# A change to a kernel

A Trainium2 kernel in raw Bass. Each change is traced through the code before it is run; then its result is given, and at the end why.

## The inputs

From the reference program:

~~~python
kernel_name = 'mk_perceiver_d2_seqx_r8_70aa50'
~~~

The reference program's inputs, by name, type and shape:

~~~text
x: float32 [2, 128, 256]
ctx_2048: float32 [2, 2048, 256]
L0_xattn_Wq: float32 [256, 2048]
L0_xattn_Wk: float32 [256, 2048]
L0_xattn_Wv: float32 [256, 2048]
L0_xattn_Wo: float32 [2048, 256]
L0_attn_W_in: float32 [256, 768]
L0_attn_b_in: float32 [768]
L0_attn_W_out: float32 [256, 256]
L0_attn_b_out: float32 [256]
L0_attn_gamma: float32 [256]
L0_attn_beta: float32 [256]
L0_ffn_gate_w: float32 [8, 256]
L0_ffn_expert_w: float32 [8, 256, 256]
L0_ffn_expert_b: float32 [8, 256]
L1_xattn_Wq: float32 [256, 256]
L1_xattn_bq: float32 [256]
L1_xattn_Wkv: float32 [256, 512]
L1_xattn_bkv: float32 [512]
L1_xattn_Wp: float32 [256, 256]
L1_xattn_bp: float32 [256]
L1_ffn_w_gate: float32 [1024, 256]
L1_ffn_w_up: float32 [1024, 256]
L1_ffn_w_down: float32 [256, 1024]
~~~

## The kernel

This version passes the check below. Parts that the changes do not touch are left out, as marked.

~~~python
from collections import defaultdict
from contextlib import ExitStack
from itertools import chain
import numpy as np
import concourse.bass as bass
from concourse import mybir
F32 = mybir.dt.float32
BF16 = mybir.dt.bfloat16
FP16 = mybir.dt.float16
FP8 = mybir.dt.float8e4
I32 = mybir.dt.int32
U32 = mybir.dt.uint32
# ... lines 13 to 15 left out
P = 128
B, S, D = 2, 128, 256
SKV = 2048
KD = D // P
KT = B * SKV // P
KTB = SKV // P
H0, HD0 = 16, 128
# ... lines 23 to 25 left out
E = 8
FF = 1024
NF = FF // P
SEG, DIL = 64, 2
MXB = 32
MX_SLICES = 8
MX_SLICE = 3 * D * FF // P // MX_SLICES
# ... lines 33 to 39 left out
UNITS = B * H0
# ... lines 41 to 44 left out
GROUP = 4
GROUPS = KTB // GROUP
LATE = 8
QUARTERS = 4
BLK = 512
# ... lines 50 to 63 left out
SEMAPHORES = """
# ... lines 65 to 71 left out
    kv k_biased v_biased v_abs k_steps k_rounded k_pool k_cut k_turned0 k_turned1 mx_steps mx_round mx_done mx_turned
    v_scale_pe v_scale_dve v_rounded_dve v_rounded_pool q_zeros
    mix_pe0 mix_act0 mix_dve0 mix_pool0 ex_pe0 ex_act0 ex_dve0 qu_pe0 qu_act0 qu_dve0
# ... lines 75 to 81 left out
CONSTANTS = steps("zeros ones minus_half ident ident16 ident_fp16 iota iota_f")
V_SCALE_PE = steps("turned inverse")
V_SCALE_DVE = steps("top clamp over diag0 diag1 inverse")
MIX_PE = steps("xT q k v a yT out")
MIX_ACT = (steps("xT k_norm v_norm yT"), steps("xT q k v k_norm v_norm yT out"))
MIX_DVE = (steps("q k v y added"), steps("y"))
MIX_POOL = (steps("gamma beta plus_norm plus_bias turn0 turn1 cos rotated product norms root unit"),
            steps("gamma beta plus_norm plus_bias q k v turn0 turn1 cos rotated product norms root unit added"))
EX_PE = steps("xT gate prod0 prod1 prod2 prod3 prod4 prod5 prod6 prod7 coefT bias")
EX_ACT = steps("xT exp coefT")
EX_DVE = steps("logits best gap where where_f plus_one first second coef0 coef1 coef a0 a1 a2 a3 a4 a5 a6 a7 bias")
QU_PE = steps("xT q qT")
QU_ACT = steps("xT qT0 qT1 qT2 qT3")
QU_DVE = steps("biased amax clamp inverse over up both0 both1")
AT_PE = steps("yT0 out0 yT1 out1")
AT_ACT = steps("yT0 out0 yT1 out1")
AT_DVE = steps("total0 over_total0 over_sum0 total1 over_total1 over_sum1 added1")
AT_POOL = steps("bias added0 added1")
DIL_PE = steps("own xT nat s0 s1 t0 t1 pv")
DIL_ACT = steps("xT nat0 nat1 exp0 exp1 t0 t1")
DIL_DVE = steps("parity apart0 apart1 top0 less0 top1 less1 den inv share over added")
FF_PE = steps("aT g0 u0 g1 u1 g2 u2 g3 u3 mT0 mT1 out")
FF_ACT = (steps("aT tanh0 up0 tanh1 up1 tanh2 up2 tanh3 up3 mT0 mT1"), steps("aT gate0 gate1 gate2 gate3 mT0 mT1"))
FF_POOL = (steps("a_unit a_scaled a_power a_back mid0 mid1 unit0 scaled0 mid2 power0 back0 mid3 unit1 scaled1 power1 back1"),
           steps("unit0"))
MX = steps("amax power scale top bottom up expo units cut")
BLOCKS = (steps("amax clamp over power rounded"), steps("amax clamp over power scaled rounded back"))
BY_POOL = 2
# ... lines 110 to 116 stand in the diff
MIX_WOVEN = "plus xT qkv0 qkv1+plus_q qkv2+plus_k plus_v turn turning squares product unit united a yT out added"
EX_WOVEN = "norm applied apply xT gate gap coef+prod0 prod1+add0 prod2+add1 prod3+add2 prod4+add3 prod5+add4 prod6+add5 " \
    "prod7+add6 coefT+add7 bias add8"
QU_WOVEN = "norm applied apply xT q both qT"
OUT_WOVEN = ("gather0 yT0 out0 added0", "gather1 yT1 out1 added1")
DIL_WOVEN = "norm apply own xT nat s0 s1+exp0 t0+exp1 t1+den pv"
FF_WOVEN = "norm applied units scaled round back aT g0 u0 g1+mid0 u1 g2+mid1 units0 u2+scaled0 g3+round0 u3+mid2 back0 mT0+mid3 "\
    "units1 scaled1 round1 back1 mT1 down"
QU_AT = dict(norm=(29, 1), apply=(29, 3), xT=(30, 1), q=(30, 3), both=(31, 0), qT=(31, 2))
def spread(ap, dim, n):
    ap = ap.unsqueeze(dim)
    shape = list(ap.shape)
    shape[dim] = n
    return ap.broadcast_to(shape)
def half_of(h, n):
    return slice(h * n // 2, (h + 1) * n // 2)
def flat(ap):
    names = "abcde"[:len(ap.shape) - 1]
    return ap if len(names) == 1 else ap.rearrange(f"p {' '.join(names)} -> p ({' '.join(names)})")
def slots(places):
    return {name: 4 * u + k for name, (u, k) in places.items()}
def woven(text, start):
    at, slot = {}, start
    for group in text.split():
# ... lines 141 to 164 left out
class Tiles:
    def __init__(self, nc, stack):
        def sb(name, shape, dt=F32):
            return stack.enter_context(nc.sbuf_tensor(name, shape, dt))
        self.psum = stack.enter_context(nc.psum_tensor("psum", [P, 8 * 512], F32))
        self.ident = sb("ident", [P, P])
# ... lines 171 to 186 left out
        self.v_abs = sb("v_abs", [P, D])
# ... lines 188 to 192 left out
        self.mx_T = first[:, 0:MX_TILES * P].bitcast(BF16).rearrange("p (n c) -> p n c", c=P)
        half = KD * E * D
# ... lines 195 to 198 left out
        self.expert_b = self.v_abs[0:E, :]
        self.gateT = sb("gateT", [P, KD, E])
        self.logits = sb("logits", [P, E])
# ... lines 202 to 204 left out
        self.iota_i = sb("iota_i", [P, E], I32)
        self.iota_f = sb("iota_f", [P, E])
        self.second = sb("second", [P, 1])
        self.first = sb("first", [P, 1])
        self.coef = sb("coef", [P, 2, E])
        self.coefT = sb("coefT", [E, P])
# ... lines 211 to 229 left out
        def sb(name, shape, dt=F32):
            return stack.enter_context(nc.sbuf_tensor(name, shape, dt))
# ... lines 232 to 242 left out
        self.u_parts = sb("u_parts", [P, 2, D], FP16)
        self.uT_parts = sb("uT_parts", [P, 2, KD, P], FP16)
        self.uT_sb = sb("uT_sb", [P, 2, KD, P])
        self.oT_sb = sb("oT_sb", [P, P])
        self.v_top = sb("v_top", [P, D])
        self.neg_max = sb("neg_max", [P, 2])
        self.row_sum = sb("row_sum", [P, UNITS])
        self.inv_sum = sb("inv_sum", [P, 1])
        self.wkv_land = flat(self.e_all)[:, 0:KD * 2 * D].rearrange("p (k n) -> p k n", k=KD)
        self.c_land = m.v_raw[:, KTB:KT, :]
        self.late_land = flat(m.cT[:, 1]).bitcast(F32).rearrange("p (t d) -> p t d", d=D)
class ContextTiles:
    def __init__(self, nc, stack):
        def sb(name, shape, dt=F32):
            return stack.enter_context(nc.sbuf_tensor(name, shape, dt))
        self.wkv = [sb(f"wkv{n}", [P, KD, 2 * D], FP16) for n in range(2)]
        self.bkv = sb("bkv", [P, 2 * D])
        self.k_tmp = sb("k_tmp", [P, D])
        self.k_amax = sb("k_amax", [P, H1])
        self.k_inv = sb("k_inv", [P, H1])
        self.k_int = sb("k_int", [P, 2, D], BF16)
        self.k_scale = sb("k_scale", [P, 2, H1])
        self.k_full = sb("k_full", [P, D])
        self.k_parts = sb("k_parts", [P, 2, H1, 2, HD1], FP16)
class SliceTiles:
    def __init__(self, nc, stack):
        def sb(name, shape, dt=F32):
            return stack.enter_context(nc.sbuf_tensor(name, shape, dt))
        self.land = [sb(f"mx_land{n}", [P, MX_SLICE]) for n in range(2)]
        self.tmp = sb("mx_tmp", [P, MX_SLICE])
        self.amax = sb("mx_amax", [P, MX_SLICE // MXB])
        self.lim = sb("mx_lim", [P, 2, MX_SLICE // MXB])
        self.mx_q = sb("mx_q", [P, MX_SLICE], BF16)
        self.inverse = sb("v_inverse", [P, KD])
        self.diagonals = sb("v_diagonals", [P, D])
class MixTiles:
    def __init__(self, nc, stack, b, turned=None):
        def sb(name, shape, dt=F32):
            return stack.enter_context(nc.sbuf_tensor(f"{name}{b}", shape, dt))
        self.xm = sb("xm", [P, D])
        self.qkv = sb("qkv", [P, 3 * D])
        self.turned = (sb("turned", [P, D]) if turned is None else turned).rearrange("p (a n) -> p a n", a=2)
class AheadTiles:
    def __init__(self, nc, stack, m):
        def sb(name, shape, dt=F32):
            return stack.enter_context(nc.sbuf_tensor(name, shape, dt))
        self.expert_wT = sb("expert_wT", [P, KD, E * D])
        self.wp1 = sb("wp1", [P, KD, D])
        self.bp1 = sb("bp1", [P, D])
        self.sets = sb("sets", [P, SETS])
        self.mask = self.sets[:, 0:OWN]
        self.pair = self.sets[:, OWN:OWN + P]
        self.row_mask = self.sets[:, OWN + P:OWN + P + DIL]
        self.blocks = self.sets[:, OWN + P + DIL:SETS - DIL]
        self.halves = self.sets[:, SETS - DIL:SETS]
class AttentionTiles:
    def __init__(self, nc, stack, m):
        def sb(name, shape, dt=F32):
            return stack.enter_context(nc.sbuf_tensor(name, shape, dt))
        self.att = sb("att", [P, B, D])
        self.taken = sb("taken", [P, 2, D])
        self.sums = sb("sums1", [P, UNITS, NC])
        self.total = sb("total", [P, UNITS])
# ... lines 306 to 309 left out
        def sb(name, shape, dt=F32):
            return stack.enter_context(nc.sbuf_tensor(name, shape, dt))
# ... lines 312 to 321 left out
class FeedTiles:
    def __init__(self, nc, stack, m):
        def sb(name, shape, dt=F32):
            return stack.enter_context(nc.sbuf_tensor(name, shape, dt))
        self.w_inT = m.mx_T[:, 0:2 * NF * KD, :].rearrange("p (i f k) c -> p i f k c", i=2, k=KD)
        self.w_outT = m.mx_T[:, 2 * NF * KD:, :].rearrange("p (n f) c -> p f n c", n=KD)
# ... lines 328 to 374 left out
def pe_turn_batch(pe, m, src, ps):
    for k in range(KD):
        ins = pe.transpose(ps[:, k * P:(k + 1) * P], src[:, k * P:(k + 1) * P], m.ident[:, :])
# ... lines 378 to 380 left out
        ins = pe.matmul(ps, m.xnT[:, k, b * P:(b + 1) * P], w[:, k, :], start=k == 0, stop=k == KD - 1)
    return ins
def sp_load(sp, m, c, d, s, t):
    c_dram = t["ctx_2048"].rearrange("b (k p) d -> p (b k) d", p=P)
    def context(n):
        tiles = slice(n * GROUP, (n + 1) * GROUP)
        sp.dma_start(c.c_land[:, tiles, :], c_dram[:, tiles, :]).then_inc(s[f"c_in{n}"], 16)
    def late(n):
        tiles = slice(n * LATE, (n + 1) * LATE)
        sp.dma_start(c.late_land[:, tiles, :], c_dram[:, KTB + n * LATE:KTB + (n + 1) * LATE, :]).then_inc(
# ... lines 391 to 416 left out
def sp_cross(sp, m, c, d, g, s, t):
    for u in range(UNITS + 2):
        if u + 3 < UNITS:
            sp.wait_ge(s["qk_mm"], u + 2)
            sp_load_query(sp, c, s, t, u + 3)
        if 4 <= u <= UNITS + 1:
            if u > 4:
                sp.wait_ge(s["head_out"], u - 4)
            sp_load_output(sp, c, s, t, u - 2)
        if 0 < u <= UNITS:
            v = u - 1
            if v > 1:
                sp.wait_ge(s["pv"], v - 1)
            sp.wait_ge(s["e_hi"], v + 1)
            sp.dma_start_transpose(c.eT[:, v % 2, 0], c.e_hi[:, :]).then_inc(s[f"hi_turned{v % 2}"], 16)
            sp.wait_ge(s["e_lo"], v + 1)
            sp.dma_start_transpose(c.eT[:, v % 2, 1], c.e_lo[:, :]).then_inc(s[f"lo_turned{v % 2}"], 16)
            sp_turn_values(sp, c, s, v - 2)
        if 0 < u <= H0:
            for kt in (2 * u - 2, 2 * u - 1):
                sp.wait_ge(s["k_cut"], kt + 1)
                sp.dma_start_transpose(m.kT[:, :, kt * P:(kt + 1) * P], flat(d.k_parts[:, kt % 2])).then_inc(
                    s[f"k_turned{kt % 2}"], 16)
        if 4 <= u < 4 + GROUPS:
            tiles = slice((u - 4) * GROUP, (u - 3) * GROUP)
            sp.wait_ge(s["late_hi"], 2)
            sp.wait_ge(s["late_lo"], 2)
# ... lines 444 to 461 stand in the diff
            weights = m.mix
            for n in ("W_in", "W_out"):
                sp.dma_start(weights[n], t["L0_attn_" + n].rearrange("(k p) n -> p k n", p=P)).then_inc(
                    s["mix_in"], 16)
            for n in ("b_in", "b_out", "gamma", "beta"):
                sp.dma_start(weights[n], t["L0_attn_" + n].partition_broadcast(P)).then_inc(s["mix_in"], 16)
            for n in ("rot_cos", "rot_sin"):
                sp.dma_start(weights[n], t[n]).then_inc(s["mix_in"], 16)
        if u == H0 + 4:
            sp.wait_ge(s["v_scale_pe"], V_SCALE_PE["turned"])
            sp.wait_ge(s["pv"], H0)
            sp.dma_start(m.gateT[:, :, :], t["gate_wT"].rearrange("(k p) e -> p k e", p=P)).then_inc(s["gate_in"], 16)
            sp.dma_start(m.expert_b[:, :], t["L0_ffn_expert_b"]).then_inc(s["gate_in"], 16)
            sp_load_experts(sp, m, s, t, 0)
        if u == H0 + 11:
            sp.wait_ge(s["ex_pe0"], EX_PE["prod3"])
            sp_load_experts(sp, m, s, t, 1)
        if u == H0 + 12:
            sp.wait_ge(s["ex_pe0"], EX_PE["prod7"])
            sp.dma_start(m.wq1[:, :, :], t["L1_xattn_Wq"].rearrange("(k p) n -> p k n", p=P)).then_inc(s["wq1_in"], 16)
            sp.dma_start(m.bq1[:, :], t["L1_xattn_bq"].partition_broadcast(P)).then_inc(s["wq1_in"], 16)
def sp_turn_values(sp, c, s, v):
    if 0 <= v < TURNED:
        if v > 0:
# ... lines 486 to 489 left out
def sp_load_slice(sp, g, s, t, n):
    sp.dma_start(g.land[n % 2][:, :], t["mx_weights"][:, n * MX_SLICE:(n + 1) * MX_SLICE]).then_inc(
        s[f"mx_in{n % 2}"], 16)
def sp_load_experts(sp, m, s, t, half):
    n = E // 2 * D
    sp.dma_start(m.expert_wT[:, :, :], t["expert_wT"].rearrange("(k p) n -> p k n", p=P)
                 [:, :, half * n:(half + 1) * n]).then_inc(s[f"expert_in{half}"], 16)
def pool_constants(pool, m, c, s):
    pool.memset(m.ident[:, :], 0.0).then_inc(s["constants"], 1)
# ... lines 499 to 501 left out
    pool.affine_select(out=m.ident[:, :], in_=m.ident[:, :], compare_op=ALU.not_equal, fill=1.0,
                       base=0, pattern=[[-1, P]], channel_multiplier=1).then_inc(s["constants"], 1)
    pool.wait_ge(s["constants"], CONSTANTS["ident"])
    pool.tensor_copy(m.ident16[:, :], m.ident[:, :]).then_inc(s["constants"], 1)
    pool.tensor_copy(m.ident_fp16[:, :], m.ident[:, :]).then_inc(s["constants"], 1)
    pool.iota(m.iota_i[:, :], [[1, E]], base=0, channel_multiplier=0).then_inc(s["constants"], 1)
# ... lines 508 to 511 left out
    for n in range(GROUPS):
        tiles = slice(n * GROUP, (n + 1) * GROUP)
        if n < BY_POOL:
            pool.wait_ge(s[f"c_in{n}"], 16)
            pool.tensor_copy(m.c_nat[:, 0, 0, tiles, :], c.c_land[:, tiles, :]).then_inc(s["c_hi_pool"], 1)
# ... lines 517 to 519 left out
        pool.tensor_tensor(m.c_nat[:, 0, 1, tiles, :], c.c_land[:, tiles, :], m.c_nat[:, 0, 0, tiles, :],
# ... lines 521 to 528 left out
def pool_cross(pool, m, c, d, g, s, side):
    full = d.k_full.rearrange("p (h d) -> p h d", h=H1)
    for u in range(UNITS + 3):
# ... lines 532 to 535 left out
                pool.wait_ge(s[f"u_turned{(w - 1) % 2}"], 16 * ((w - 1) // 2 + 1))
            pool.tensor_tensor(c.u_parts[:, 1, :], c.u_sb[:, :], c.u_parts[:, 0, :], ALU.subtract).then_inc(s["u_lo"], 1)
        side.upto(4 * u + 1)
        if u in (1, 2):
            tiles = slice((u - 1) * LATE, u * LATE)
            pool.wait_ge(s["late_hi"], u)
            pool.tensor_tensor(m.c_nat[:, 1, 1, tiles, :], c.late_land[:, tiles, :], m.c_nat[:, 1, 0, tiles, :],
                               ALU.subtract).then_inc(s["late_lo"], 1)
        for kt in (2 * u, 2 * u + 1) if u < H0 else ():
            ints = d.k_int[:, kt % 2, :].rearrange("p (h d) -> p h d", h=H1)
            scale = spread(d.k_scale[:, kt % 2, :], 2, HD1)
            hi, lo = (d.k_parts[:, kt % 2, :, n, :] for n in range(2))
            pool.wait_ge(s["k_rounded"], kt + 1)
            if kt > 1:
                pool.wait_ge(s[f"k_turned{kt % 2}"], 16 * (kt // 2))
            if kt > 0:
                pool.wait_ge(s["k_cut"], kt)
            pool.tensor_tensor(full, ints, scale, ALU.mult).then_inc(s["k_pool"], 1)
            pool.tensor_tensor(hi, ints, scale, ALU.mult).then_inc(s["k_pool"], 1)
            pool.wait_ge(s["k_pool"], 2 * kt + 2)
            pool.tensor_tensor(lo, full, hi, ALU.subtract).then_inc(s["k_cut"], 1)
            if kt % 2 == 0:
                pool_turned_values(pool, c, s, w)
        if u >= H0:
            pool_turned_values(pool, c, s, w)
# ... lines 561 to 568 stand in the diff
    b, at = u // H0, u % 2
    ps = m.bank(4)
    pe.wait_ge(s["xnT_out"], b + 1)
    pe.wait_ge(s[f"wqk_in{at}"], 32 * (u // 2 + 1))
    if u > 0:
        pe.wait_ge(s["qk_lo"], u)
    for k in range(KD):
        ins = pe.matmul(ps[:, 0:P], c.wq_h[:, at, k, :], m.xnT[:, k, b * P:(b + 1) * P], start=k == 0,
                        stop=k == KD - 1)
    ins.then_inc(s["q_mm"], 1)
def pe_fold_key(pe, m, c, s, u):
    ps = m.bank(4)
    pe.wait_ge(s["q_copied"], u + 1)
    for k in range(KD):
        ins = pe.matmul(ps[:, (k + 1) * P:(k + 2) * P], c.wk_h[:, u % 2, k * P:(k + 1) * P], c.qT[:, :],
                        start=True, stop=True)
    ins.then_inc(s["qk_mm"], 1)
def act_query(act, m, c, s, u):
    act.wait_ge(s["q_mm"], u + 1)
    if u > 0:
        act.wait_ge(s["qk_mm"], u)
    act.mul(c.qT[:, :], m.bank(4)[:, 0:P], float(UP / np.sqrt(HD0))).then_inc(s["q_copied"], 1)
def act_fold_key(act, m, c, s, u):
    act.wait_ge(s["qk_mm"], u + 1)
# ... lines 593 to 599 left out
def pe_setup(pe, m, c, s):
# ... lines 601 to 603 left out
    pe.wait_ge(s["constants"], CONSTANTS["ident"])
# ... lines 605 to 624 left out
def pe_turn_context(pe, m, c, s, h):
# ... lines 626 to 629 left out
    for j in range(2):
        for k in range(KD):
            ins = pe.transpose(ps[:, (j * KD + k) * P:(j * KD + k + 1) * P],
                               c.c_land[:, 2 * h + j, k * P:(k + 1) * P], m.ident[:, :])
# ... lines 634 to 642 left out
def act_setup(act, m, c, d, s):
# ... lines 644 to 650 left out
    def split(n):
        tiles = slice(n * GROUP, (n + 1) * GROUP)
        act.wait_ge(s[f"c_in{n}"], 16)
        act.copy(m.c_nat[:, 0, 0, tiles, :], c.c_land[:, tiles, :]).then_inc(s["c_hi_act"], 1)
# ... lines 655 to 697 left out
def pe_cross(pe, m, c, d, g, s, side):
    s_ps, kv_ps, o_ps, u_ps = m.bank(0, 4), m.bank(5), m.bank(6), m.bank(7)[:, 0:D]
# ... lines 700 to 712 left out
    def keys_values(kt):
# ... lines 714 to 719 left out
        for k in range(KD):
            for w_part, c_part in TERMS:
                ins = pe.matmul(kv_ps, m.cT[:, kt // KTB, c_part, kt % KTB, k, :], d.wkv[w_part][:, k, :],
# ... lines 723 to 741 left out
    def turn_values(w):
        pe.wait_ge(s["u_out"], w + 1)
        pe.wait_ge(s["added"], w)
        for k in range(KD):
            ins = pe.transpose(o_ps[:, k * P:(k + 1) * P], c.u_sb[:, k * P:(k + 1) * P], m.ident[:, :])
        ins.then_inc(s["uT"], 1)
    def value_product(w):
        if w > 0:
            pe.wait_ge(s["added"], w)
        pe.wait_ge(s[f"wvo_in{w % 3}"], 32 * (w // 3 + 1))
        for k in range(KD):
            ins = pe.matmul(o_ps[:, D:D + P], c.wv_h[:, w % 3, k, :], c.uT_sb[:, w % 2, k, :], start=k == 0,
                            stop=k == KD - 1)
        ins.then_inc(s["oT"], 1)
    def output_product(w):
        pe.wait_ge(s["oT_out"], w + 1)
        pe.matmul(o_ps[:, 0:D], c.oT_sb[:, :], c.wo_h[:, w % 3, :], start=True, stop=True).then_inc(s["head_out"], 1)
    for u in range(UNITS + 3):
        v = u - 2
        if 0 < u < UNITS:
            score(u)
        side.upto(4 * u)
        if u + 2 < UNITS:
            pe_query(pe, m, c, s, u + 2)
# ... lines 766 to 776 stand in the diff
        if 0 <= v < UNITS:
            attend(v, 0)
        drain(u, 0)
        side.upto(4 * u + 1)
        w, last = turned_due(u), last_due(u)
        if w is not None:
            pe.wait_ge(s["uT_out"], w + 1)
            value_product(w)
            if last is not None:
                output_product(w)
        if 0 <= v < UNITS:
            attend(v, 1)
        drain(u, 1)
        if last is not None:
            turn_values(last)
        side.upto(4 * u + 2)
        if u + 2 < UNITS:
            pe_fold_key(pe, m, c, s, u + 2)
        if 0 <= v < UNITS:
            attend(v, 2)
        drain(u, 2)
        side.upto(4 * u + 3)
        if last is not None:
            pe.wait_ge(s["uT_copied"], last - TURNED + 1)
            value_product(last)
        elif w is not None:
# ... lines 803 to 808 stand in the diff
        if last is not None:
            output_product(last)
def act_cross(act, m, c, s, side):
    s_ps, o_ps, u_ps = m.bank(0, 4), m.bank(6), m.bank(7)[:, 0:D]
    def turned_out(w):
        act.wait_ge(s["oT"], w + 1)
        if w > 0:
            act.wait_ge(s["head_out"], w)
        act.copy(c.oT_sb[:, :], o_ps[:, D:D + P]).then_inc(s["oT_out"], 1)
    for u in range(UNITS + 3):
        v, w, last = u - 2, turned_due(u), last_due(u)
        if u in (1, 2):
            tiles = slice((u - 1) * LATE, u * LATE)
            act.wait_ge(s[f"late_in{u - 1}"], 16)
            act.copy(m.c_nat[:, 1, 0, tiles, :], c.late_land[:, tiles, :]).then_inc(s["late_hi"], 1)
        side.upto(4 * u)
        if u + 2 < UNITS:
            act_query(act, m, c, s, u + 2)
        side.upto(4 * u + 1)
        if w is not None:
            turned_out(w)
        if u < UNITS:
            act.wait_ge(s["max"], u + 1)
            if u > 0:
                act.wait_ge(s["e_lo"], u)
# ... lines 834 to 849 left out
        if 0 <= v < UNITS:
# ... lines 851 to 854 left out
            elif v > TURNED:
# ... lines 856 to 863 left out
def dve_cross(dve, m, c, d, g, s, side):
    s_ps, kv_ps, o_ps = m.bank(0, 4), m.bank(5), m.bank(6)
# ... lines 866 to 873 left out
        dve.wait_ge(s["e_hi"], v + 1)
        if v > 0:
            dve.wait_ge(s[f"lo_turned{(v - 1) % 2}"], 16 * ((v - 1) // 2 + 1))
        dve.tensor_tensor(c.e_lo[:, :], c.e_all[:, :], c.e_hi[:, :], ALU.subtract).then_inc(s["e_lo"], 1)
    dve.wait_ge(s["bkv_in"], 16)
    for u in range(UNITS + 3):
        v, w, last = u - 2, turned_due(u), last_due(u)
        if 0 < u <= UNITS:
            remainder(u - 1)
        if u < UNITS:
            limit = c.neg_max[:, u % 2:u % 2 + 1]
            dve.wait_ge(s["scores"], u + 1)
            if u > 1:
                dve.wait_ge(s["exp"], u - 1)
            dve.tensor_reduce(limit, s_ps, AX.X, ALU.max, negate=True).then_inc(s["raw_max"], 1)
            dve.wait_ge(s["raw_max"], u + 1)
            dve.tensor_scalar(limit, limit, 1.0 / UP, float(np.log(E_UP)), ALU.mult, ALU.add).then_inc(s["max"], 1)
        if 0 <= v < UNITS:
            if v > 0:
                dve.wait_ge(s["u_out"], v)
            dve.wait_ge(s["exp"], v + 1)
            dve.reciprocal(c.inv_sum[:, :], c.row_sum[:, v:v + 1]).then_inc(s["inv_sum"], 1)
        if u < H0:
            dve_key_tile(dve, m, d, s, 2 * u)
# ... lines 898 to 910 stand in the diff
            add_output(w)
        if u < H0:
            dve_key_tile(dve, m, d, s, 2 * u + 1)
# ... lines 914 to 922 stand in the diff
        side.upto(4 * u + 3)
        for q in range(1, 4):
            drain(u, q)
        if last is not None:
            add_output(last)
def dve_key_tile(dve, m, d, s, kt):
    ps, v_tile = m.bank(5), m.v_raw[:, kt, :]
    heads = d.k_tmp.rearrange("p (h d) -> p h d", h=H1)
    dve.wait_ge(s["kv"], kt + 1)
    dve.scalar_tensor_tensor(v_tile, ps[:, D:2 * D], 1.0 / UP, d.bkv[:, D:2 * D], ALU.mult, ALU.add).then_inc(
        s["v_biased"], 1)
    if kt > 0:
        dve.wait_ge(s["k_rounded"], kt)
    dve.scalar_tensor_tensor(d.k_tmp[:, :], ps[:, 0:D], 1.0 / UP, d.bkv[:, 0:D], ALU.mult, ALU.add).then_inc(
        s["k_biased"], 1)
    dve.wait_ge(s["k_biased"], kt + 1)
    dve.tensor_reduce(d.k_amax[:, :], heads, AX.X, ALU.max, apply_absolute_value=True).then_inc(s["k_steps"], 1)
    dve.wait_ge(s["k_steps"], 4 * kt + 1)
    dve.tensor_scalar(d.k_amax[:, :], d.k_amax[:, :], 1.0 / 127.0, 1e-8, ALU.mult, ALU.max).then_inc(s["k_steps"], 1)
    dve.wait_ge(s["k_steps"], 4 * kt + 2)
    dve.reciprocal(d.k_inv[:, :], d.k_amax[:, :]).then_inc(s["k_steps"], 1)
    if kt > 1:
        dve.wait_ge(s["k_cut"], kt - 1)
    dve.tensor_scalar(d.k_scale[:, kt % 2, :], d.k_amax[:, :], K_UP, None, ALU.mult)
# ... lines 947 to 951 left out
def dve_value_tops(dve, m, c, s, quarter):
    tiles = slice(quarter * KT // QUARTERS, (quarter + 1) * KT // QUARTERS)
    dve.wait_ge(s["v_biased"], tiles.stop)
    if quarter > 1:
        dve.wait_ge(s["v_abs"], 2 * quarter - 1)
    dve.tensor_reduce((c.v_top if quarter else m.v_abs)[:, :], m.v_raw[:, tiles, :].rearrange("p t d -> p d t"), AX.X,
                      ALU.max, apply_absolute_value=True).then_inc(s["v_abs"], 1)
    if quarter > 0:
        dve.wait_ge(s["v_abs"], 2 * quarter)
        dve.tensor_tensor(m.v_abs[:, :], m.v_abs[:, :], c.v_top[:, :], ALU.max).then_inc(s["v_abs"], 1)
def dve_slice_units(dve, g, s, n):
    base, sem = len(MX) * n, s["mx_steps"]
    land, lim = g.land[n % 2], g.lim
    blocks = land.rearrange("p (n m) -> p n m", m=MXB)
    tmp = g.tmp.rearrange("p (n m) -> p n m", m=MXB)
    am = g.amax[:, :]
    dve.wait_ge(s[f"mx_in{n % 2}"], 16 * (n // 2 + 1))
    if n > 0:
        dve.wait_ge(s["mx_done"], n)
    dve.tensor_reduce(am, blocks, AX.X, ALU.max, apply_absolute_value=True).then_inc(sem, 1)
    dve.wait_ge(sem, base + MX["amax"])
    dve.tensor_scalar(am.bitcast(I32), am.bitcast(I32), EXPONENT, None, ALU.bitwise_and).then_inc(sem, 1)
    dve.wait_ge(sem, base + MX["power"])
    dve.tensor_scalar(am, am, 0.25, 2.0 ** -126, ALU.mult, ALU.max).then_inc(sem, 1)
    dve.wait_ge(sem, base + MX["scale"])
    dve.tensor_scalar(lim[:, 0, :], am, 6.0, None, ALU.mult).then_inc(sem, 1)
    dve.tensor_scalar(lim[:, 1, :], am, -6.0, None, ALU.mult).then_inc(sem, 1)
    dve.tensor_scalar(am, am, ROUND / 2.0, None, ALU.mult).then_inc(sem, 1)
    dve.tensor_scalar(g.tmp[:, :].bitcast(I32), land[:, :].bitcast(I32), EXPONENT, None,
                      ALU.bitwise_and).then_inc(sem, 1)
    dve.wait_ge(sem, base + MX["expo"])
    dve.scalar_tensor_tensor(tmp, tmp, ROUND / 2.0, spread(am, 2, MXB), ALU.mult, ALU.max).then_inc(sem, 1)
def pool_slice_round(pool, g, s, n):
    land = g.land[n % 2][:, :]
    pool.wait_ge(s["mx_steps"], len(MX) * n + MX["units"])
    pool.tensor_tensor(land, land, g.tmp[:, :], ALU.add).then_inc(s["mx_round"], 1)
    pool.wait_ge(s["mx_round"], 2 * n + 1)
    pool.tensor_tensor(land, land, g.tmp[:, :], ALU.subtract).then_inc(s["mx_round"], 1)
def dve_slice_cut(dve, g, s, n):
    blocks = g.land[n % 2].rearrange("p (n m) -> p n m", m=MXB)
    dve.wait_ge(s["mx_round"], 2 * n + 2)
    dve.tensor_tensor(blocks, blocks, spread(g.lim[:, 0, :], 2, MXB), ALU.min).then_inc(s["mx_steps"], 1)
    dve.wait_ge(s["mx_steps"], len(MX) * (n + 1))
    if n > 0:
        dve.wait_ge(s["mx_turned"], 16 * n)
    dve.tensor_tensor(g.mx_q.rearrange("p (n m) -> p n m", m=MXB), blocks, spread(g.lim[:, 1, :], 2, MXB),
                      ALU.max).then_inc(s["mx_done"], 1)
def dve_value_scales(dve, m, g, s, ps):
    top, sem = m.v_scale[:, :], s["v_scale_dve"]
    dve.wait_ge(s["v_scale_pe"], V_SCALE_PE["turned"])
    dve.tensor_reduce(top, ps[:, 0:D].rearrange("p (k s) -> p k s", k=KD), AX.X, ALU.max).then_inc(sem, 1)
    dve.wait_ge(sem, V_SCALE_DVE["top"])
    dve.tensor_scalar(top, top, 1.0 / 127.0, 1e-8, ALU.mult, ALU.max).then_inc(sem, 1)
    dve.wait_ge(sem, V_SCALE_DVE["clamp"])
    dve.reciprocal(g.inverse[:, :], top).then_inc(sem, 1)
    dve.wait_ge(sem, V_SCALE_DVE["over"])
    for k in range(KD):
        dve.tensor_scalar(g.diagonals[:, k * P:(k + 1) * P], m.ident[:, :], g.inverse[:, k:k + 1], 1.0 / N_UP,
                          ALU.mult, ALU.mult).then_inc(sem, 1)
def dve_value_inverses(dve, m, s, ps):
    dve.wait_ge(s["v_scale_pe"], V_SCALE_PE["inverse"])
    dve.wait_ge(s["scores"], H0)
    dve.tensor_copy(m.mix["v_inv"], ps[:, 0:D]).then_inc(s["v_scale_dve"], 1)
def value_round(engine, m, s, n):
    read = (n - 1) // 2
    if n < 2:
        engine.wait_ge(s["v_scale_dve"], V_SCALE_DVE["inverse"])
    if n > 0:
        engine.wait_ge(s["v_rounded_dve"], read // 2 + 1)
    if read > 0:
        engine.wait_ge(s["v_rounded_pool"], (read + 1) // 2)
    tiles = slice(2 * n, 2 * n + 2)
    engine.tensor_tensor(m.v_int[:, tiles, :], m.v_raw[:, tiles, :], spread(m.mix["v_inv"], 1, 2), ALU.mult).then_inc(
        s["v_rounded_pool" if n % 2 else "v_rounded_dve"], 1)
def sp_ahead(sp, a, s, t):
    sp.wait_ge(s["added"], UNITS)
    sp.dma_start(a.expert_wT[:, :, :], t["expert_wT"].rearrange("(k p) n -> p k n", p=P)).then_inc(
        s["expert_in2"], 16)
    sp.dma_start(a.wp1[:, :, :], t["L1_xattn_Wp"].rearrange("(k p) n -> p k n", p=P)).then_inc(s["ahead_in"], 16)
    sp.dma_start(a.bp1[:, :], t["L1_xattn_bp"].partition_broadcast(P)).then_inc(s["ahead_in"], 16)
    sp.dma_start(a.sets[:, :], t["dil_sets"]).then_inc(s["ahead_in"], 16)
def dve_mix(dve, m, x, s, b, room, at):
    sem, w = s[f"mix_dve{b}"], m.mix
    x_b, n_b, m_b = m.x_res[:, b, :], m.xn[:, b, :], x.xm[:, :]
    yield at["norm"]
    dve.wait_ge(s["added"], (b + 1) * H0)
    dve_norm(dve, m, s, b, NORM["mix"], x_b, room)
    yield at["again"]
    if not room.shared:
# ... lines 1041 to 1048 stand in the diff
        cols = slice(parts.start * D, parts.stop * D)
        dve.wait_ge(s[f"mix_pe{b}"], MIX_PE["xT"] + parts.stop)
        dve.tensor_tensor(x.qkv[:, cols], room[1 + n][:, 0:len(parts) * D], w["b_in"][:, cols], ALU.add).then_inc(
            sem, len(parts))
    yield at["a"]
    dve.wait_ge(s[f"mix_pe{b}"], MIX_PE["a"])
    if room.shared:
        dve.wait_ge(s[f"mix_pool{b}"], MIX_POOL[b]["q"])
    else:
        dve.wait_ge(sem, MIX_DVE[b]["q"])
    dve.scalar_tensor_tensor(m_b, room[0][:, 0:D], 1.0, x.qkv[:, 0:D], ALU.add, ALU.mult).then_inc(sem, 1)
    yield at["out"]
    if not room.shared:
        dve.wait_ge(s[f"mix_pe{b}"], MIX_PE["out"])
        dve.wait_ge(s[f"mix_pool{b}"], MIX_POOL[b]["plus_bias"])
        dve.tensor_tensor(x_b, x_b, room[2][:, 0:D], ALU.add).then_inc(sem, 1)
def pool_mix(pool, m, x, s, b, room, at):
    sem, w = s[f"mix_pool{b}"], m.mix
    x_b, n_b, m_b = m.x_res[:, b, :], m.xn[:, b, :], x.xm[:, :]
    yield at["norm"]
    pool_normed(pool, m, s, b, NORM["mix"], room, x_b, n_b)
    yield at["again"]
    pool_normed(pool, m, s, b, NORM["mix_twice"], room, n_b, m_b)
    yield at["scaled"]
    pool.wait_ge(s["mix_in"], 16 * 8)
# ... lines 1074 to 1077 left out
    yield at["plus"]
# ... lines 1079 to 1081 left out
    for n, name in enumerate("qkv" if room.shared else ""):
        yield at[f"plus_{name}"]
        cols = slice(n * D, (n + 1) * D)
# ... lines 1085 to 1117 left out
def pe_mix(pe, m, x, s, b, room, at):
    sem, w = s[f"mix_pe{b}"], m.mix
    yield at["xT"]
    pe.wait_ge(s["v_scale_dve"], V_SCALE_DVE["inverse"])
# ... lines 1122 to 1127 left out
    yield from pe_leave(pe, room, at["xT"], s[f"mix_act{b}"], MIX_ACT[b]["xT"])
    for n, parts in enumerate(room.rounds(3)):
        yield at[f"qkv{n}"]
        if n == 0:
            pe.wait_ge(s[f"mix_act{b}"], MIX_ACT[b]["xT"])
        if n >= len(room.places) and not room.shared:
            pe.wait_ge(s[f"mix_dve{b}"], room.rounds(3)[n - len(room.places)].stop)
        cols = slice(parts.start * D, parts.stop * D)
        pe_times(pe, m, b, w["W_in"][:, :, cols], room[1 + n][:, 0:len(parts) * D]).then_inc(sem, len(parts))
        yield from pe_leave(pe, room, at[f"qkv{n}"], s[f"mix_act{b}"], MIX_ACT[b]["xT"] + parts.stop)
# ... lines 1138 to 1152 left out
def act_mix(act, m, x, s, b, room, at):
    sem = s[f"mix_act{b}"]
    yield at["xT"]
    act.wait_ge(s[f"mix_pe{b}"], MIX_PE["xT"])
# ... lines 1157 to 1177 left out
def dve_experts(dve, m, s, b, room, at):
    sem, pe_sem = s[f"ex_dve{b}"], s[f"ex_pe{b}"]
    x_b = m.x_res[:, b, :]
    yield at["norm"]
# ... lines 1182 to 1186 left out
    yield at["apply"]
# ... lines 1188 to 1190 left out
    dve.wait_ge(pe_sem, EX_PE["gate"])
    dve.tensor_copy(m.logits[:, :], room[1][:, 0:E]).then_inc(sem, 1)
# ... lines 1193 to 1215 left out
    for n, parts in enumerate(room.rounds(E)):
        yield at[f"prod{n}"]
        for e in parts:
            dve.wait_ge(pe_sem, EX_PE[f"prod{e}"])
# ... lines 1220 to 1223 left out
    dve.wait_ge(pe_sem, EX_PE["bias"])
    dve.wait_ge(sem, EX_DVE["a7"])
    dve.tensor_tensor(x_b, x_b, room[3 + len(room.rounds(E))][:, 0:D], ALU.add).then_inc(sem, 1)
def pe_experts(pe, m, s, b, room, at, expert_wT=None):
    sem, rounds, count = s[f"ex_pe{b}"], room.rounds(E), len(room.places)
    def wait_place(n):
        last = n - count
        if last == 0:
            pe.wait_ge(s[f"ex_act{b}"], EX_ACT["xT"])
        elif last == 1:
            pe.wait_ge(s[f"ex_dve{b}"], EX_DVE["logits"])
        elif 2 <= last < 2 + len(rounds) and not room.shared:
            pe.wait_ge(s[f"ex_dve{b}"], EX_DVE["coef"] + rounds[last - 2].stop)
        elif last == 2 + len(rounds):
            pe.wait_ge(s[f"ex_act{b}"], EX_ACT["coefT"])
    yield at["xT"]
    pe.wait_ge(s[f"ln{b}"], NORM_STEPS * NORM["experts"])
    pe_turn_batch(pe, m, m.xn[:, b, :], room[0]).then_inc(sem, 1)
    yield from pe_leave(pe, room, at["xT"], s[f"ex_act{b}"], EX_ACT["xT"])
    yield at["gate"]
    pe.wait_ge(s["gate_in"], 32)
    pe.wait_ge(s[f"ex_act{b}"], EX_ACT["xT"])
    pe_times(pe, m, b, m.gateT, room[1][:, 0:E]).then_inc(sem, 1)
    yield from pe_leave(pe, room, at["gate"], s[f"ex_dve{b}"], EX_DVE["logits"])
    for n, parts in enumerate(rounds):
        yield at[f"prod{n}"]
        wait_place(2 + n)
        if b == 0:
            pe.wait_ge(s[f"expert_in{parts.start // (E // 2)}"], 16)
            w, lo = m.expert_wT, parts.start % (E // 2)
# ... lines 1254 to 1262 left out
    pe.transpose(room[2 + len(rounds)][0:E, 0:P], m.coef[:, 0, :], m.ident[:, :]).then_inc(sem, 1)
# ... lines 1264 to 1269 left out
    yield from pe_leave(pe, room, at["bias"], s["ex_taken"], E + 1)
def act_experts(act, m, s, b, room, at, taken=None):
    sem = s[f"ex_act{b}"]
    yield at["xT"]
    act.wait_ge(s[f"ex_pe{b}"], EX_PE["xT"])
# ... lines 1275 to 1278 left out
    for e in range(E if room.shared else 0):
        yield at[f"prod{e}"]
        act.wait_ge(s[f"ex_pe{b}"], EX_PE[f"prod{e}"])
# ... lines 1282 to 1286 left out
    act.wait_ge(s[f"ex_pe{b}"], EX_PE["coefT"])
    act.copy(m.coefT[:, :], room[2 + len(room.rounds(E))][0:E, 0:P]).then_inc(sem, 1)
    if room.shared:
        yield at["bias"]
        act.wait_ge(s[f"ex_pe{b}"], EX_PE["bias"])
        act.wait_ge(s["ex_added"], E - 1)
        act.copy(taken[:, E % 2, :], room[3 + E][:, 0:D]).then_inc(s["ex_taken"], 1)
def dve_queries(dve, m, s, b, room, at):
    sem, n_b = s[f"qu_dve{b}"], m.xn[:, b, :]
    yield at["norm"]
    if room.shared:
        dve.wait_ge(s["ex_added"], E + 1)
# ... lines 1299 to 1301 left out
    yield at["apply"]
# ... lines 1303 to 1317 left out
    dve.wait_ge(sem, QU_DVE["inverse"])
# ... lines 1319 to 1323 left out
    for part in range(2):
        dve.tensor_scalar(m.q_both[:, b, :, part, :], heads, ROUND, -ROUND, ALU.add, ALU.add).then_inc(sem, 1)
def pe_queries(pe, m, s, b, room, at):
    sem = s[f"qu_pe{b}"]
    yield at["xT"]
    pe.wait_ge(s[f"ln{b}"], NORM_STEPS * NORM["attend"])
    pe_turn_batch(pe, m, m.xn[:, b, :], room[0]).then_inc(sem, 1)
    yield from pe_leave(pe, room, at["xT"], s[f"qu_act{b}"], QU_ACT["xT"])
    yield at["q"]
    pe.wait_ge(s[f"qu_act{b}"], QU_ACT["xT"])
# ... lines 1334 to 1340 left out
        ins = pe.transpose(room[2].bitcast(FP16)[:, g * P:(g + 1) * P], q_all[:, g * P:(g + 1) * P],
                           m.ident_fp16[:, :])
    ins.then_inc(sem, 1)
    yield from pe_leave(pe, room, at["qT"], s[f"qu_act{b}"], QU_ACT["qT3"])
def act_queries(act, m, s, b, room, at):
    sem = s[f"qu_act{b}"]
    yield at["xT"]
    act.wait_ge(s[f"qu_pe{b}"], QU_PE["xT"])
# ... lines 1349 to 1352 left out
    for r in range(KG):
        rows = slice(r * DW, (r + 1) * DW)
        act.copy(m.qT[rows, b, :, r, :], room[2].bitcast(FP16)[rows, 0:H1 // KG * P].rearrange(
            "p (g c) -> p g c", c=P)).then_inc(sem, 1)
def pool_experts(pool, m, s, b, room, at, taken=None):
    x_b = m.x_res[:, b, :]
    yield at["norm"]
    pool_normed(pool, m, s, b, NORM["experts"], room, x_b, m.xn[:, b, :])
    for e in range(E + 1 if room.shared else 0):
# ... lines 1362 to 1366 left out
def pool_queries(pool, m, s, b, room, at):
    yield at["norm"]
# ... lines 1369 to 1387 left out
def pe_attention(pe, m, x, s, side):
    def second(u, q):
        if NC * u + q > 1:
            pe.wait_ge(s["q_exp"], NC * u + q - 1)
        elif q == 1:
# ... lines 1393 to 1462 left out
def back(copy, x, m, n):
    tiles = slice(n * BLK // P, (n + 1) * BLK // P)
    return copy(flat(x.yT[:, (UNITS - 1) % 2, tiles, :]), m.bank(back_bank(n)))
def sp_attention(sp, x, s):
    for u in range(UNITS - 1):
        for half in range(NH):
# ... lines 1469 to 1471 left out
            tiles = slice(half * KT // 2, (half + 1) * KT // 2)
            sp.dma_start_transpose(x.yT[:, u % 2, tiles, :],
# ... lines 1474 to 1486 left out
def pool_attention(pool, m, x, s, side):
    for u in range(UNITS):
        b, h = u // H1, u % H1
        least = m.least[:, u:u + 1]
        for k in range(NB // 2):
# ... lines 1492 to 1498 left out
            elif k < NB // 2 - 1:
# ... lines 1500 to 1506 left out
def dve_output(dve, m, x, s, b, half, room, at):
    sem, x_b, heads = s[f"at_dve{b}"], m.x_res[:, b, :], H1 // 2
    units = slice(b * H1 + half * heads, b * H1 + (half + 1) * heads)
# ... lines 1510 to 1546 left out
def pe_output(pe, m, x, a, s, b, half, room, at):
# ... lines 1548 to 1553 left out
    pe.transpose(room[0][:, 0:P], x.att[:, b, cols], m.ident[:, :]).then_inc(sem, 1)
# ... lines 1555 to 1562 left out
def act_output(act, m, x, s, b, half, room, at):
# ... lines 1564 to 1566 left out
    if room.shared:
        yield at[f"out{half}"]
        act.wait_ge(s[f"at_pe{b}"], AT_PE[f"out{half}"])
        if b == 0:
            act.wait_ge(s["ex_added"], E + 1)
# ... lines 1572 to 1574 left out
def dve_dilated(dve, m, x, a, s, b, room, at):
    sem, x_b = s[f"dil_dve{b}"], m.x_res[:, b, :]
    yield at["norm"]
# ... lines 1578 to 1582 left out
    yield at["apply"]
# ... lines 1584 to 1588 left out
        ins = dve.tensor_scalar(x.mine.rearrange("p (n r d) -> p n r d", r=DIL, d=HD1)[:, :, r, :],
                                x_b.rearrange("p (n r d) -> p n r d", r=DIL, d=HD1)[:, :, r, :],
                                m.moments[:, b, 0:1], x.parity[:, r:r + 1], ALU.subtract, ALU.mult)
# ... lines 1592 to 1616 left out
def dve_scores_less(dve, x, a, s, b, room, n):
    sem, pairs = s[f"dil_dve{b}"], slice(n * DG, (n + 1) * DG)
# ... lines 1619 to 1624 left out
def pe_dilated(pe, m, x, a, s, b, room, at):
# ... lines 1626 to 1631 left out
        ins = pe.matmul(room[1][:, k * OWN:(k + 1) * OWN], x.mine[:, k * P:(k + 1) * P], a.pair[:, 0:OWN], start=True,
                        stop=True)
    ins.then_inc(sem, 1)
    yield from pe_leave(pe, room, at["own"], s[f"dil_dve{b}"], DIL_DVE["apart1"])
    yield at["xT"]
    pe_turn_batch(pe, m, x.mine, room[0]).then_inc(sem, 1)
    yield from pe_leave(pe, room, at["xT"], s[f"dil_act{b}"], DIL_ACT["xT"])
# ... lines 1639 to 1641 left out
    for n in range(KD):
        yield at[f"s{n}"]
        scores = room[3 + n][:, 0:DG * OWN]
        pe.matmul(scores.rearrange("p (a s) -> p a s", a=DG), m.ident[:, :], spread(a.mask, 1, DG), start=True,
                  stop=False)
        pe.wait_ge(s[f"dil_act{b}"], DIL_ACT["xT"])
# ... lines 1648 to 1650 left out
    for n in range(KD):
# ... lines 1652 to 1654 left out
        for j in range(DIL):
            pairs = slice(n * DG + DIL * j, n * DG + DIL * (j + 1))
            ins = pe.transpose(room[5 + n][:, j * P:(j + 1) * P], flat(x.sc[:, pairs, :]), m.ident[:, :])
# ... lines 1658 to 1662 left out
        ins = pe.matmul(room[7][:, n * DIL * DW:(n + 1) * DIL * DW], x.scT[:, n, :], flat(x.nat[:, n]), start=True,
                        stop=True)
    ins.then_inc(sem, 1)
    yield from pe_leave(pe, room, at["pv"], s[f"dil_dve{b}"], DIL_DVE["over"])
def act_dilated(act, m, x, a, s, b, room, at):
    sem = s[f"dil_act{b}"]
    yield at["xT"]
    act.wait_ge(s[f"dil_pe{b}"], DIL_PE["xT"])
# ... lines 1671 to 1696 left out
def dve_block_scale(dve, sem, src, tmp, amax, power, over):
    blocks, scaled = (z.rearrange("p (n m) -> p n m", m=MXB) for z in (src, tmp))
    dve_block_powers(dve, sem, src, amax, power, over)
    dve.wait_ge(sem, BLOCKS[1]["over"])
    dve.scalar_tensor_tensor(scaled, blocks, FP8_UNIT * 2.0, spread(over, 2, MXB), ALU.mult, ALU.mult).then_inc(sem, 1)
# ... lines 1702 to 1704 left out
def dve_block_round(dve, sem, tmp, low, dst, power):
    whole, out = (z.rearrange("p (n m) -> p n m", m=MXB) for z in (low, dst))
    dve.wait_ge(sem, BLOCKS[1]["scaled"])
# ... lines 1708 to 1710 left out
def dve_feed(dve, m, x, s, b, room, at):
    x_b, n_b, mid_sem = m.x_res[:, b, :], m.xn[:, b, :], s[f"ff_mid{b}"]
    nb = D // MXB
    yield at["norm"]
# ... lines 1715 to 1719 left out
    yield at["apply"]
# ... lines 1721 to 1753 left out
def dve_woven_half(dve, x, s, b, h, at):
# ... lines 1755 to 1759 left out
    dve.wait_ge(s[f"ff_pool{b}"], FF_POOL[b][f"scaled{h}"])
# ... lines 1761 to 1782 left out
def pool_times_blocks(pool, sem, count, factors, constant, scaled, src, dst):
    pool.tensor_scalar(scaled, factors, constant, None, ALU.mult).then_inc(sem, 1)
    pool.wait_ge(sem, count)
    blocks, out = (z.rearrange("p (n m) -> p n m", m=MXB) for z in (src, dst))
    return pool.tensor_tensor(out, blocks, spread(scaled, 2, MXB), ALU.mult)
def pool_feed_woven(pool, m, x, s, b, at):
    sem, nb, count = s[f"ff_pool{b}"], D // MXB, FF_POOL[b]
    def middle(n):
        cols = slice(n * D, (n + 1) * D)
# ... lines 1792 to 1807 left out
    yield at["scaled"]
# ... lines 1809 to 1837 left out
def pe_feed(pe, m, x, s, b, room, at):
# ... lines 1839 to 1848 left out
    pe.wait_ge(s["mx_turned"], 16 * MX_SLICES)
# ... lines 1850 to 1854 left out
        ins = pe.transpose(room[0].bitcast(BF16)[:, k * P:(k + 1) * P], x.a_q[:, k * P:(k + 1) * P], m.ident16[:, :])
    ins.then_inc(sem, 1)
    yield from pe_leave(pe, room, at["aT"], s[f"ff_act{b}"], FF_ACT[b]["aT"])
    for n, parts in enumerate(rounds):
        for i, name in enumerate("gu"):
            yield at[f"{name}{n}"]
            pe.wait_ge(s[f"ff_act{b}"], FF_ACT[b]["aT"])
            tiles = slice(parts.start * D // P, parts.stop * D // P)
            for k in range(KD):
                ins = pe.matmul(room[1 + 2 * n + i][:, 0:len(parts) * D], x.aT[:, k, :], x.w_inT[:, i, tiles, k, :],
# ... lines 1865 to 1868 left out
            elif room.shared:
# ... lines 1870 to 1911 left out
def pool_dilated(pool, m, s, b, room, at):
    yield at["norm"]
    pool_norm(pool, m, s, b, NORM["dilated"], room)
def pool_feed(pool, m, x, s, b, room, at):
    yield at["norm"]
# ... lines 1917 to 1921 left out
def perceiver(nc, t):
    pe, act, dve, pool, sp = nc.tensor, nc.scalar, nc.vector, nc.gpsimd, nc.sync
    with ExitStack() as stack:
        s = {n: stack.enter_context(nc.semaphore(n)) for n in SEMAPHORES.split()}
        m = Tiles(nc, stack)
        with ExitStack() as local:
# ... lines 1928 to 1934 left out
            mix, experts, queries = slots(MIX_AT), slots(EX_AT), slots(QU_AT)
# ... lines 1936 to 1953 left out
        with ExitStack() as local:
# ... lines 1955 to 1957 left out
            mix = dict(norm=0, again=2, scaled=4) | woven(MIX_WOVEN, NC)
# ... lines 1959 to 2018 left out
def kernel(**inputs):
# ... lines 2020 to 2026 left out
    arrays["in_expert_wT"] = np.ascontiguousarray(inputs["L0_ffn_expert_w"].reshape(E * D, D).T)
# ... lines 2028 to 2034 left out
~~~

## The check

Each version is built for the chip and then run in the instruction-level simulator with its race detector on. The run must end, and the outputs must be finite and agree with the reference within bounds. A version can fail by a data race, a semaphore race, a deadlock, NaN or inf, wrong values, a read of memory that it has not written, or a refusal by the build. The simulator fills memory that was never written with NaN and refuses most reads of bytes that still belong to an earlier tile.

## Change 1, to the kernel above

~~~diff
--- before.py
+++ after.py
@@ -110,7 +110,7 @@
 WARM = 10
 NORM = steps("cross mix mix_twice experts attend dilated feed")
 NORM_STEPS = 4
-MIX_AT = dict(norm=(19, 2), again=(19, 3), apply=(20, 0), scaled=(20, 2), plus=(20, 3), xT=(21, 0), qkv0=(21, 1), qkv1=(22, 0),
+MIX_AT = dict(norm=(19, 2), again=(20, 0), scaled=(20, 2), plus=(20, 3), xT=(21, 0), qkv0=(21, 1), qkv1=(22, 0),
               turn=(22, 1), squares=(23, 0), product=(23, 1), unit=(23, 1), a=(24, 0), yT=(24, 3), out=(25, 0))
 EX_AT = dict(norm=(25, 0), apply=(25, 2), xT=(26, 0), gate=(26, 1), gap=(26, 2), coef=(26, 3), prod0=(27, 0),
              prod1=(27, 2), prod2=(28, 1), prod3=(28, 3), coefT=(29, 0), bias=(29, 1))
@@ -444,18 +444,18 @@
             for part in range(2):
                 sp.dma_start_transpose(m.cT[:, 1, part, tiles].rearrange("p t k s -> p (t k) s"),
                                        flat(m.c_nat[:, 1, part, tiles])).then_inc(s["late_turned"], 16)
-        n = (u - H0) // 2
-        if u >= H0 and (u - H0) % 2 == 0 and n <= MX_SLICES:
-            if n > 0:
-                tiles = slice((n - 1) * MX_SLICE // P, n * MX_SLICE // P)
-                sp.wait_ge(s["mx_done"], n)
-                if tiles.stop * P > KD * E * D:
-                    sp.wait_ge(s["ex_pe0"], EX_PE["prod7"])
-                sp.dma_start_transpose(m.mx_T[:, tiles, :], g.mx_q[:, :]).then_inc(s["mx_turned"], 16)
-            else:
-                sp.wait_ge(s["k_turned0"], 16 * H0)
-                sp.wait_ge(s["k_turned1"], 16 * H0)
-                sp_load_slice(sp, g, s, t, 0)
+        if u == H0:
+            sp.wait_ge(s["k_turned0"], 16 * H0)
+            sp.wait_ge(s["k_turned1"], 16 * H0)
+            sp_load_slice(sp, g, s, t, 0)
+            sp_load_slice(sp, g, s, t, 1)
+        n, part = divmod(u - H0 - 1, 2)
+        if part == 0 and 0 < n <= MX_SLICES:
+            tiles = slice((n - 1) * MX_SLICE // P, n * MX_SLICE // P)
+            sp.wait_ge(s["mx_done"], n)
+            if tiles.stop * P > KD * E * D:
+                sp.wait_ge(s["ex_pe0"], EX_PE["prod7"])
+            sp.dma_start_transpose(m.mx_T[:, tiles, :], g.mx_q[:, :]).then_inc(s["mx_turned"], 16)
             if n + 1 < MX_SLICES:
                 sp_load_slice(sp, g, s, t, n + 1)
         if u == H0 + 2:
@@ -561,8 +561,9 @@
         side.upto(4 * u + 2)
         if H0 + 2 <= u < H0 + 2 + KT // 4:
             value_round(pool, m, s, 2 * (u - H0 - 2) + 1)
-        if H0 <= u < UNITS and (u - H0) % 2 == 0:
-            pool_slice_round(pool, g, s, (u - H0) // 2)
+        n, part = divmod(u - H0 - 1, 2)
+        if part == 0 and 0 <= n < MX_SLICES:
+            pool_slice_round(pool, g, s, n)
         side.upto(4 * u + 3)
     side.rest()
 def pe_query(pe, m, c, s, u):
@@ -766,11 +767,6 @@
         if u < H0:
             keys_values(2 * u)
         if u == H0 + 1:
-            pe.wait_ge(s["v_abs"], 2 * QUARTERS - 1)
-            for k in range(KD):
-                ins = pe.transpose(kv_ps[:, k * P:(k + 1) * P], m.v_abs[:, k * P:(k + 1) * P], m.ident[:, :])
-            ins.then_inc(s["v_scale_pe"], 1)
-        if u == H0 + 2:
             pe.wait_ge(s["v_scale_dve"], V_SCALE_DVE["diag1"])
             pe.matmul(kv_ps[:, 0:D], m.ones[:, :], g.diagonals[:, :], start=True, stop=True).then_inc(
                 s["v_scale_pe"], 1)
@@ -803,6 +799,11 @@
             output_product(w)
         if u < H0:
             keys_values(2 * u + 1)
+        if u == H0:
+            pe.wait_ge(s["v_abs"], 2 * QUARTERS - 1)
+            for k in range(KD):
+                ins = pe.transpose(kv_ps[:, k * P:(k + 1) * P], m.v_abs[:, k * P:(k + 1) * P], m.ident[:, :])
+            ins.then_inc(s["v_scale_pe"], 1)
         if 0 <= v < UNITS:
             attend(v, 3)
         drain(u, 3)
@@ -898,13 +899,11 @@
         if 0 < u <= H0 and u % (H0 // QUARTERS) == 0:
             dve_value_tops(dve, m, c, s, u // (H0 // QUARTERS) - 1)
         if u == H0 + 1:
-            dve_value_scales(dve, m, g, s, kv_ps)
+            dve_value_inverses(dve, m, s, kv_ps)
         side.upto(4 * u)
-        n = (u - H0) // 2
-        if H0 < u < UNITS and (u - H0) % 2 == 0:
-            dve_slice_units(dve, g, s, n)
-        elif H0 < u < UNITS:
-            dve_slice_cut(dve, g, s, n)
+        n, part = divmod(u - H0 - 1, 2)
+        if 0 <= n < MX_SLICES:
+            (dve_slice_cut if part else dve_slice_units)(dve, g, s, n)
         side.upto(4 * u + 1)
         drain(u, 0)
         if w is not None:
@@ -914,9 +913,7 @@
         if u + 2 < UNITS:
             dve_fold_key(dve, m, c, s, u + 2)
         if u == H0:
-            dve_slice_units(dve, g, s, n)
-        if u == H0 + 2:
-            dve_value_inverses(dve, m, s, kv_ps)
+            dve_value_scales(dve, m, g, s, kv_ps)
         side.upto(4 * u + 2)
         if H0 + 2 <= u < H0 + 2 + KT // 4:
             value_round(dve, m, s, 2 * (u - H0 - 2))
@@ -1041,8 +1038,8 @@
         dve_normed(dve, m, s, b, NORM["mix"], x_b, n_b)
     dve.wait_ge(s[f"ln{b}"], NORM_STEPS * NORM["mix"])
     dve_norm(dve, m, s, b, NORM["mix_twice"], n_b, room)
+    yield at["scaled"]
     if not room.shared:
-        yield at["apply"]
         dve_normed(dve, m, s, b, NORM["mix_twice"], n_b, m_b)
     for n, parts in enumerate(() if room.shared else room.rounds(3)):
         yield at[f"qkv{n}"]
~~~

### Trace

1. The diff, hunk by hunk.
- `MIX_AT`: `again` moves to (20,0) and `apply` goes.
- SP: slices 0 and 1 load at u = 16. The transposes of `mx_q` move from even u to odd u.
- Pool: `pool_slice_round` moves to u = 17, 19, ...
- PE: the transposes of `v_abs` into bank 5 move from u = 17 to late in u = 16. The `ones` matmul on `g.diagonals` moves from 18 to 17.
- DVE: `dve_value_inverses` moves to u = 17, and `dve_value_scales` to u = 16 in place of `dve_slice_units(0)`. Units and cuts shift by one u.
- `dve_mix`: `yield at["scaled"]` now comes before the test of `room.shared`.

2. Do the schedule keys exist? `MIX_AT` keeps `scaled=(20, 2)`, and the woven dict has `scaled=4` with `again=2`. The slots stay increasing: 78, 80, 82 in the first case and 0, 2, 4 in the second. The shared room yields once more and issues nothing there. No printed line still yields `apply` for the mix. Closed.

3. Do the slice loops reach all eight slices? With H0 = 16 and UNITS = 32, SP runs u = 0..33.
- `divmod(u - 17, 2)` gives n = 1 at u = 19, n = 4 at 25 and n = 8 at 33, so the last transpose is issued.
- Pool rounds n = 0 at 17, 3 at 23 and 7 at 31.
- DVE does units(0) at 17, cut(0) at 18, units(7) at 31 and cut(7) at 32, inside range(35).

`mx_turned` reaches 128, which is 16 * MX_SLICES.

4. Can these waits form a cycle? SP at u = 19 waits for `mx_done` 1, given by cut(0) on DVE at u = 18. Cut(1) at u = 20 waits for `mx_turned` 16, issued by SP at u = 19. Before that, SP needs `e_lo` 19, which DVE gives at the start of u = 19. At the end, SP at 33 waits for `mx_done` 8, from DVE at 32. No cycle is seen.

5. Are the land buffers safe? Slice 2 goes into land[0] after `mx_done` 1. Units(2) waits for `mx_in0` >= 32. Slices 0 and 1 use different semaphores. `mx_q` is rewritten only after `mx_turned` 16n. For n = 6, tiles.stop * P = 4608 exceeds 4096, so SP waits for `prod7` at u = 29. PE issues that product at slot (28,3), and the second expert half was requested by SP at u = 27. Closed.

6. Does bank 5 clash? PE waits for `v_abs` 7. DVE gives that at u = 16, after its last key tile (kt = 31, u = 15). The bank reads of that tile are ordered before by the wait on `k_biased` 32. The reduce in `dve_value_scales` waits for `turned`, and the `ones` matmul waits for `diag1`, after the reduce. `dve_value_inverses` waits for `inverse` and for `scores` 16. The bank is handed over properly.

7. Who held the bytes of `g.inverse` and `g.diagonals` before? `SliceTiles` and `ContextTiles` are separate classes. Before the first load into `g.land`, SP waits for `k_turned0` and `k_turned1` at 16 * H0 = 256. Those count DMA transposes that read `d.k_parts`, so the printed waits treat `g` as lying over `d`. The allocation lines are left out.

8. If both start at the same place, the bytes per partition are as follows. `pool_attention` uses `u // H1` for b over UNITS = 32 and B = 2, so H1 = 16 and HD1 = 16.
- Context: wkv 2 * 2048 = 4096; bkv to 6144; k_tmp to 7168; k_amax and k_inv to 7296; k_int to 8320; k_scale to 8448; k_full to 9472; k_parts to 11520. Half 1 of `k_parts` is 10496..11520.
- Slices: land to 6144; tmp to 9216; amax to 9312; lim to 9504; mx_q to 11040; inverse at 11040; diagonals from 11048, or 11072 with 32-byte padding, to about 12072.

`v_inverse` and the first part of `v_diagonals` fall in half 1 of `k_parts`, which kt = 31 uses.

9. What orders the DVE writes after the last read of that half? Before the change, `dve_slice_units(0)` at u = 16 waited for `mx_in0` >= 16. That load was issued only after both `k_turned` counts, and `dve_value_scales` at u = 17 came behind it on DVE. In the new code the first `mx_in0` wait is at u = 17, while `dve_value_scales` already runs at u = 16.

10. Does another path cover it? Its own waits are `v_scale_pe` 1 and its own steps. PE's increment waits for `v_abs` 7, a DVE count.
- `remainder(15)` waits for `lo_turned0` of v = 14, from SP at u = 15.
- SP turns kt = 30 and 31 at u = 16, after the `e` transposes of that u. A consumer needing v = 15 turned is `attend(15)`, at PE u = 17.
- The last key tile on DVE waits only for `k_cut` 30, not for 32 and not for `k_turned1` 256.

Even a chain reaching SP's u = 16 `e` transposes would not order a later DMA. The Trainium skill's DMA page says only a DMA's full completion count shows that it is done. No printed line on PE or DVE waits for `k_turned`. Some waits inside `dve_fold_key` and `attend` are left out, but the loads for query 18 come from SP at u = 15.

11. Is Pool's last write covered? `lo` for kt = 31 is written at Pool u = 15 and counted as `k_cut` 32. DVE reads no such count before the scales. The same bytes may therefore also meet an unordered Pool write.

12. Weighing. The slice pipeline, bank 5 and the mix slots hold. The moved `dve_value_scales` loses the `mx_in0` gate and writes `g.inverse` and `g.diagonals` with nothing ordering it against the DMA read of `k_parts` half 1. The expected failure is a data race in SBUF. The remaining doubt is the omitted placement of `g`.

Verdict before the run: it fails with a data race (chance of passing: 24 in 100).

### Result

The version failed with a data race.

~~~text
RaceCondition: Single-core race (core 0)
WRITE(v_inverse) without proper synchronization with prior op READ(k_parts) that updates k_turned1 to 256, but this WRITE only waited on k_turned1 >= 240. The prior op is SDMA packets on HWDGE queue of SP (qSPDynamicHW) engines 0,1,2,3,4,5,6,7,8,9,10,11,12,13,14,15 (#164 on engine 0).
Prior Instruction I-6311 :  SP DmaTransposeAnt wait:S[k_cut]>=32 out=[dt.float16@kT_set+3968:[[16384, 128], [4096, 4], [1, 128]]] in=[dt.float16@k_parts_set+512:[[1024, 128], [1, 512]]] tile_src_rows=16 tile_src_cols=128  update:S[k_turned1]+=16
Current Instruction I-4985 : DVE Reciprocal wait:S[v_scale_dve]>=2 out=[dt.float32@v_inverse_set:[[2, 128], [1, 2]]] in=[dt.float32@v_scale_set:[[2, 128], [1, 2]]]  update:S[v_scale_dve]++1
~~~

## Trying a fix

Steps 8 to 10 found this. The DVE `reciprocal` writes `v_inverse` over `k_parts`, which SP's transpose reads for kt = 31; that read ends at `k_turned1` 256, but the write is ordered only after 240. It needs the wait for 256 before it, which also covers `g.diagonals`.

~~~diff
--- before.py
+++ after.py
@@ -1001,4 +1001,5 @@
     dve.tensor_scalar(top, top, 1.0 / 127.0, 1e-8, ALU.mult, ALU.max).then_inc(sem, 1)
     dve.wait_ge(sem, V_SCALE_DVE["clamp"])
+    dve.wait_ge(s["k_turned1"], 16 * H0)
     dve.reciprocal(g.inverse[:, :], top).then_inc(sem, 1)
     dve.wait_ge(sem, V_SCALE_DVE["over"])
~~~

Half 1 is transposed 16 times, so 256 is the full count and includes the last read; the Pool write for kt = 31 precedes it through `k_cut` 32. The new risk is a cycle, but SP at u = 16 needs `e_lo` 16, given earlier in that u, and the old `mx_in0` wait stood at this same DVE place. A race in left-out placements of the moved work remains possible. Chance of passing: 77 in 100.

The patched version passed the check.

The run confirms that waiting for 256 ends the reported race and closes no cycle; the patched version was not run on a chip. It cures the fault and keeps the scales at u = 16. It gives up an overlap: from the reciprocal on, DVE waits for the last half 1 transpose. The same wait before the call would also hold the reduce and clamp. That it covers all of `g.diagonals` rests on left-out placement.

## Why change 1 failed

A compute engine's write that is to follow a DMA's read of the same bytes must be ordered after the end of that read, as by a wait for that DMA's full completion count; the Trainium skill's DMA page says that only the full count shows that a DMA is done. Before the change, `dve_slice_units` for slice 0 protected these lines, because its wait covered a load that SP issued only after both `k_turned` counts were full. A chip can be harmed too: DVE could overwrite key parts still being read, giving wrong keys (not run).

The trace in hindsight. The forecast was right. Steps 8 and 9 decided it, and both hold. Steps 7 and 8 rested on the left-out placement of `g`; the message settles the overlap of `v_inverse` with `k_parts`. Step 10 could not see every left-out wait; the message settles that 256 was not awaited and adds that 240 was. Step 11's possible second fault, against Pool's last `lo` write, is not named by the message and stays open for the failing version. In the patched version it is closed: SP issues the transpose of kt = 31 only after `k_cut` 32, so waiting for that transpose also orders the reciprocal after the Pool write.

To carry over. When a write into a tile laid over earlier buffers moves ahead of another instruction on its engine, check whether that instruction's wait was the only thing ordering it after the last use of those bytes, and compare the awaited count with the count that this use reaches when it completes.
